# A change to a kernel

A Trainium2 kernel in Tile. Each change is traced through the code before it is run; then its result is given, and at the end why.

## The inputs

From the reference program:

~~~python
kernel_name = 'mk_gps_d2_gnn_r8_e1eda8'
~~~

The reference program's inputs, by name, type and shape:

~~~text
x: float32 [1250, 512]
src: int32 [20000]
dst: int32 [20000]
L0_gnn_W_self: float32 [512, 512]
L0_gnn_W_neigh: float32 [512, 512]
L0_gnn_bias: float32 [512]
L0_gnn_gamma: float32 [512]
L0_gnn_beta: float32 [512]
L0_mix_w: float32 [256, 512]
L0_mix_Wkqv: float32 [512, 1536]
L0_mix_bkqv: float32 [1536]
L0_mix_Wo: float32 [512, 512]
L0_mix_bo: float32 [512]
L0_mix_W1: float32 [512, 512]
L0_mix_b1: float32 [512]
L0_mix_W2: float32 [512, 512]
L0_mix_b2: float32 [512]
L0_mix_g1: float32 [512]
L0_mix_be1: float32 [512]
L0_mix_g2: float32 [512]
L0_mix_be2: float32 [512]
L0_ffn_r_w1: float32 [512, 128]
L0_ffn_r_b1: float32 [128]
L0_ffn_r_w2: float32 [128, 3]
L0_ffn_r_b2: float32 [3]
L0_ffn_wq0: float32 [512, 512]
L0_ffn_wk0: float32 [512, 512]
L0_ffn_wv0: float32 [512, 512]
L0_ffn_wo0: float32 [512, 512]
L0_ffn_wq1: float32 [512, 512]
L0_ffn_wk1: float32 [512, 256]
L0_ffn_wv1: float32 [512, 256]
L0_ffn_wo1: float32 [512, 512]
L0_ffn_wq2: float32 [512, 512]
L0_ffn_wk2: float32 [512, 64]
L0_ffn_wv2: float32 [512, 64]
L0_ffn_wo2: float32 [512, 512]
L1_gnn_eps: float32 []
L1_gnn_W1: float32 [512, 1024]
L1_gnn_b1: float32 [1024]
L1_gnn_g1: float32 [1024]
L1_gnn_be1: float32 [1024]
L1_gnn_W2: float32 [1024, 512]
L1_gnn_b2: float32 [512]
L1_gnn_g2: float32 [512]
L1_gnn_be2: float32 [512]
L1_mix_W_in: float32 [512, 512]
L1_mix_b_in: float32 [512]
L1_mix_Wq: float32 [64, 32]
L1_mix_Wk: float32 [64, 32]
L1_mix_Wv: float32 [64, 64]
L1_mix_W_out: float32 [512, 512]
L1_mix_b_out: float32 [512]
L1_ffn_W_router: float32 [512, 32]
L1_ffn_b_router: float32 [32]
L1_ffn_W_up: float32 [8, 512, 1365]
L1_ffn_b_up: float32 [8, 1365]
L1_ffn_W_down: float32 [32, 1365, 512]
L1_ffn_b_down: float32 [32, 512]
~~~

## The kernel

This version passes the check below. Parts that the changes do not touch are left out, as marked.

~~~python
from contextlib import ExitStack
import concourse.bass as bass
import concourse.tile as tile
from concourse import mybir
from concourse.masks import make_identity
from concourse._compat import with_exitstack
F32 = mybir.dt.float32
BF16 = mybir.dt.bfloat16
I16 = mybir.dt.int16
I32 = mybir.dt.int32
U32 = mybir.dt.uint32
AF = mybir.ActivationFunctionType
ALU = mybir.AluOpType
AX = mybir.AxisListType
PSUM = bass.MemoryType.PSUM
DRAM = bass.MemoryType.DRAM
N = 1250
E = 20000
D = 512
P = 128
TP = 125
NT = N // TP
EC = E // TP
ND = D // P
HEADS = 8
DH = 64
FM = 256
NE = 32
NG = 8
CAP = N // NE
FF = 1365
NF = 11
FT = FF - (NF - 1) * P
SL = 32
CH = EC // NT
SLACK = 3
HN = N // 2
PACK = 4096
CHUNKS = [range(max(0, CH * t - SLACK), min(EC, CH * (t + 1) + SLACK)) for t in range(NT)]
TILES = [[t for t in range(NT) if c in CHUNKS[t]] for c in range(EC)]
assert max(len(c) for c in CHUNKS) * TP < PACK
BLOCKS = [(0, 4), (4, 4), (8, 2)]
VEC = {}
# ... lines 44 to 49 left out
NVEC = sum(w for _, w in VEC.values())
ROWS = {n: i for i, n in enumerate(("gnn_bias", "gnn_gamma", "gnn_beta", "mix_bv", "mix_bo", "mix_b2"))}
@with_exitstack
def kernel_body(ctx: ExitStack, tc: tile.TileContext, t, out):
    nc = tc.nc
    cons = ctx.enter_context(tc.tile_pool(name="cons", bufs=1))
    small = ctx.enter_context(tc.tile_pool(name="small", bufs=4))
    resp = ctx.enter_context(tc.tile_pool(name="resp", bufs=1))
    dramp = ctx.enter_context(tc.tile_pool(name="dramp", bufs=1, space=DRAM))
    w8 = tc.alloc_tile_pool(name="w8", bufs=4)
    xr = resp.tile([TP, NT, D], F32, name="xr")
    for i in range(NT):
        nc.gpsimd.dma_start(xr[:, i, :], t["x"][i * TP:(i + 1) * TP, :])
    early = tc.alloc_tile_pool(name="early", bufs=1)
    ident = cons.tile([P, P], F32, name="ident")
    make_identity(nc, ident)
    ones = cons.tile([P, P], F32, name="ones")
    nc.vector.memset(ones, 1.0)
    neghalf = early.tile([P, FM], F32, name="neghalf")
    nc.vector.memset(neghalf, -0.5)
    eps5 = cons.tile([P, 1], F32, name="eps5")
    nc.vector.memset(eps5, 1e-5)
    iota = early.tile([P, N + 3], I16, name="iota")
    nc.gpsimd.iota(iota, pattern=[[1, N + 3]], base=0, channel_multiplier=0, allow_small_or_imprecise_dtypes=True)
    vec = cons.tile([P, NVEC], F32, name="vec")
    nc.sync.dma_start(vec, t["vec"])
    misc = cons.tile([P, 36], F32, name="misc")
    nc.sync.dma_start(misc, t["misc"].to_broadcast([P, 36]))
    edges = early.tile([TP, 2, EC], F32, name="edges")
    smod = early.tile([TP, EC], F32, name="smod")
    sval = early.tile([TP, EC], F32, name="sval")
    near = early.tile([1, 1], I32, name="near")
    wr = cons.tile([P, ND, NE], F32, name="wr")
    nc.sync.dma_start(wr, t["W_router"].rearrange("(k p) n -> p k n", p=P))
    def v_(name, c, p=P):
        a = VEC[name][0] + c
        return vec[:p, a:a + 1]
    def load_w(ap, name):
        w = w8.tile([P, ND, D], F32, name=name, tag="w8")
        nc.sync.dma_start(w, ap.rearrange("(k p) n -> p k n", p=P))
        return w
    def row(pool, name, tag="row"):
        r = pool.tile([TP, D], F32, name=name, tag=tag)
        nc.sync.dma_start(r, t["rows"][ROWS[name]:ROWS[name] + 1, :].to_broadcast([TP, D]))
        return r
    def stats(src, tiles):
        mv = small.tile([TP, NT, 2], F32, name="mv")
        rs = small.tile([TP, NT], F32, name="rs")
        a, b = tiles[0], tiles[-1] + 1
        for i in tiles:
            st = small.tile([TP, 6], F32, name="st")
            nc.vector.bn_stats(st, src(i))
            nc.vector.bn_aggr(mv[:, i, :], st)
        nc.scalar.activation(rs[:, a:b], mv[:, a:b, 1], AF.Sqrt, bias=eps5[:TP])
        nc.vector.reciprocal(rs[:, a:b], rs[:, a:b])
        return mv, rs
    def norm(dst, src, mv, rs, i):
        nc.vector.tensor_scalar(dst, src, mv[:, i, 0:1], rs[:, i:i + 1], ALU.subtract, ALU.mult)
    def to_T(psum, src, tiles, put):
        for c in range(ND):
            ps = psum.tile([P, 512], F32, name="ps_t", tag="mm")
            for j, i in enumerate(tiles):
                nc.tensor.transpose(ps[:, j * TP:(j + 1) * TP], src(i)[:, c * P:(c + 1) * P], ident[:TP, :TP])
            put(c, ps[:, :len(tiles) * TP])
    def mm_T(psum, w, xT, nk, m, width, put):
        ps = psum.tile([P, 512], F32, name="ps_f", tag="mm")
        for k in range(nk):
            nc.tensor.matmul(ps[:, :width], w(k)[:, m * P:(m + 1) * P], xT(k), start=k == 0, stop=k == nk - 1)
        put(ps[:, :width])
    def mm_N(psum, terms, put, width=D):
        ps = psum.tile([TP, 512], F32, name="ps_n", tag="mm")
        for k, (a, b) in enumerate(terms):
            nc.tensor.matmul(ps[:, :width], a, b, start=k == 0, stop=k == len(terms) - 1)
        put(ps[:, :width])
    def tiles_of(b):
        return list(range(b[0], b[0] + b[1]))
    def span(b):
        return slice(b[0] * TP, (b[0] + b[1]) * TP)
    with ExitStack() as l0:
        bigp = l0.enter_context(tc.tile_pool(name="l0big", bufs=1))
        xn = bigp.tile([TP, NT, D], F32, name="xn")
        mv, rs = stats(lambda i: xr[:, i, :], range(NT))
        for i in range(NT):
            norm(xn[:, i, :], xr[:, i, :], mv, rs, i)
        with tc.tile_pool(name="ed", bufs=1) as ed, tc.tile_pool(name="edps", bufs=1, space=PSUM) as edps:
            eidx = ed.tile([EC // 2, 2, 2, TP], I32, name="eidx")
            for j, n in enumerate(("src", "dst")):
                nc.gpsimd.dma_start(eidx[:, j, :, :], t[n].rearrange("(h c e) -> c h e", h=2, e=TP))
            eflt = ed.tile([EC // 2, 4, TP], F32, name="eflt")
            nc.vector.tensor_copy(eflt, eidx.rearrange("c j h e -> c (j h) e"))
            ps = edps.tile([P, 4, EC // 2], F32, name="ps_e")
# ... lines 141 to 146 left out
            step = ed.tile([TP, 11, CH], F32, name="step")
            nc.gpsimd.iota(step, pattern=[[TP, 11], [0, CH]], base=0, channel_multiplier=0, allow_small_or_imprecise_dtypes=True)
            step = step.rearrange("p a b -> p (a b)")
            over = ed.tile([TP, EC], F32, name="over")
# ... lines 151 to 153 left out
            under = ed.tile([TP, EC], F32, name="under")
# ... lines 155 to 158 left out
            bad = small.tile([TP, 1], F32, name="bad")
            nc.vector.tensor_reduce(bad, over, AX.X, ALU.add)
            ps = edps.tile([P, 512], F32, name="ps_b")
            nc.tensor.matmul(ps[:1, 0:1], bad, ones[:TP, 0:1], start=True, stop=True)
            nc.vector.tensor_scalar(near, ps[:1, 0:1], 0.0, None, ALU.is_equal)
        with ExitStack() as mx:
            big = mx.enter_context(tc.tile_pool(name="mxbig", bufs=1))
            blk = mx.enter_context(tc.tile_pool(name="mxblk", bufs=2))
            psum = mx.enter_context(tc.tile_pool(name="mxps", bufs=8, space=PSUM))
            wk = load_w(t["mix_Wkqv"][:, 0:D], "wk")
            wT = big.tile([P, ND, FM], F32, name="wT")
# ... lines 170 to 176 left out
            x2T = big.tile([P, ND, N], F32, name="x2T")
            mv2, rs2 = stats(lambda i: xn[:, i, :], range(NT))
            for b in BLOCKS:
                x2 = blk.tile([TP, 4, D], F32, name="x2")
                for i in tiles_of(b):
                    norm(x2[:, i - b[0], :], xn[:, i, :], mv2, rs2, i)
                def put(c, ps):
                    nc.vector.tensor_scalar(x2T[:, c, span(b)], ps, v_("mix_g1", c), v_("mix_be1", c), ALU.mult, ALU.add)
                to_T(psum, lambda i: x2[:, i - b[0], :], tiles_of(b), put)
            kp = big.tile([TP, NT, FM], F32, name="kp")
            qpT = big.tile([P, 2, N], F32, name="qpT")
            vn = big.tile([TP, NT, D], F32, name="vn")
            def project(w, bias, b):
                a = blk.tile([P, ND, 500], F32, name="kq")
                a2 = blk.tile([P, ND, 500], F32, name="kq2")
                width = b[1] * TP
                for m in range(ND):
                    def put(ps):
                        nc.vector.tensor_scalar(a[:, m, :width], ps, v_(bias, m), None, ALU.add)
                        nc.scalar.activation(a2[:, m, :width], ps, AF.Square, bias=v_(bias, m))
                    mm_T(psum, lambda k: w[:, k, :], lambda k: x2T[:, k, span(b)], ND, m, width, put)
                return a, a2
# ... lines 199 to 215 left out
            for b in BLOCKS:
                qT, q2T = project(wq, "mix_bq", b)
                width = b[1] * TP
                for m in range(2):
                    ps = psum.tile([P, 512], F32, name="ps_q", tag="mm")
# ... lines 221 to 226 left out
            ksum = big.tile([P, 2, P], F32, name="ksum")
            kv = big.tile([P, 2, D], F32, name="kv")
            for m in range(2):
                ps = psum.tile([P, 512], F32, name="ps_ks", tag="mm")
# ... lines 231 to 233 left out
                ps = psum.tile([P, 512], F32, name="ps_kv", tag="mm")
# ... lines 235 to 239 left out
            for b in BLOCKS:
                width = b[1] * TP
                ps = psum.tile([P, 512], F32, name="ps_d", tag="mm")
                for m in range(2):
                    nc.tensor.matmul(ps[:, :width], ksum[:, m, :], qpT[:, m, span(b)], start=m == 0, stop=m == 1)
                rd = blk.tile([P, 500], F32, name="rd")
                nc.vector.tensor_scalar(rd[:, :width], ps[:, :width], 1e-8, None, ALU.add)
                nc.vector.reciprocal(rd[:, :width], rd[:, :width])
                yT = blk.tile([P, ND, 500], F32, name="yT", tag="kq")
# ... lines 249 to 260 left out
            for b in BLOCKS:
                width = b[1] * TP
                h = blk.tile([TP, 4, D], F32, name="h", tag="x2")
                hT = blk.tile([P, ND, 500], F32, name="hT", tag="kq2")
                for i in tiles_of(b):
                    norm(h[:, i - b[0], :], vn[:, i, :], mv3, rs3, i)
                def put(c, ps):
                    nc.vector.tensor_scalar(hT[:, c, :width], ps, v_("mix_g2", c), v_("mix_be2", c), ALU.mult, ALU.add)
                to_T(psum, lambda i: h[:, i - b[0], :], tiles_of(b), put)
                gT = blk.tile([P, ND, 500], F32, name="gT", tag="kq")
# ... lines 271 to 275 left out
                for i in tiles_of(b):
                    s = slice((i - b[0]) * TP, (i - b[0] + 1) * TP)
                    nc.gpsimd.tensor_tensor(vn[:, i, :], vn[:, i, :], b2, ALU.add)
                    def put(ps):
                        nc.vector.tensor_add(vn[:, i, :], ps, vn[:, i, :])
                        nc.gpsimd.tensor_tensor(xr[:, i, :], xr[:, i, :], vn[:, i, :], ALU.add)
                    mm_N(psum, [(gT[:, k, s], w2[:, k, :]) for k in range(ND)], put)
        atp = tc.alloc_tile_pool(name="atp", bufs=1, side="right")
        AT = atp.tile([TP, NT, N], F32, name="AT")
# ... lines 285 to 287 left out
        with tc.If(flag == 1) as cmp:
            with tc.tile_pool(name="ohs", bufs=32) as oh, tc.tile_pool(name="dec", bufs=2) as dec, \
                    tc.tile_pool(name="ohps", bufs=2, space=PSUM) as ohps, tc.tile_pool(name="otps", bufs=4, space=PSUM) as otps:
                rows_of = {}
                def one_hot(c):
                    os = oh.tile([TP, HN], BF16, name="os")
                    nc.vector.tensor_scalar(os, iota[:TP, :HN], smod[:, c:c + 1], sval[:, c:c + 1], ALU.is_equal, ALU.mult)
                    a, n = TILES[c][0] * TP, len(TILES[c])
                    od = oh.tile([TP, 2 * TP + 3], BF16, name="od")
                    nc.vector.tensor_scalar(
                        od[:, :n * TP + 3], iota[:TP, a:a + n * TP + 3], edges[:, 1, c:c + 1], None, ALU.is_equal
                    )
                    return os, od
                for d in range(NT):
                    ps = ohps.tile([P, 2, 512], F32, name="ps_a")
# ... lines 303 to 311 left out
                    A = dec.tile([TP, N], F32, name="A")
                    for n, (x, y) in enumerate(((0, 313), (313, HN))):
                        v, lo, hi = ps[:TP, n, :y - x], A[:, x:y], A[:, HN + x:HN + y]
                        nc.vector.tensor_scalar(hi, v, -0.34 * PACK, 1.0 / PACK, ALU.add, ALU.mult)
                        nc.vector.tensor_scalar(hi, hi, 12582912.0, 12582912.0, ALU.add, ALU.subtract)
                        nc.vector.scalar_tensor_tensor(lo, hi, -float(PACK), v, op0=ALU.mult, op1=ALU.add)
                    for b in BLOCKS:
                        pt = otps.tile([TP, 4, TP], F32, name="ps_at")
                        for i in tiles_of(b):
                            nc.tensor.transpose(pt[:, i - b[0], :], A[:, i * TP:(i + 1) * TP], ident[:TP, :TP])
                        nc.scalar.copy(AT[:, b[0]:b[0] + b[1], d * TP:(d + 1) * TP], pt[:, :b[1], :])
        with cmp.Else():
            with tc.tile_pool(name="oh", bufs=6) as oh, tc.tile_pool(name="ohpg", bufs=2, space=PSUM) as ohps:
                for q in range(NT // 2):
                    pss = [ohps.tile([TP, 3, 512], F32, name=f"ps_a{j}", bufs=1) for j in range(2)]
                    for c in range(EC):
                        os = oh.tile([TP, 2 * TP], BF16, name="osg")
                        od = oh.tile([TP, N], BF16, name="odg")
                        nc.vector.tensor_scalar(
                            os, iota[:TP, q * 2 * TP:(q + 1) * 2 * TP], edges[:, 0, c:c + 1], None, ALU.is_equal
                        )
                        nc.vector.tensor_scalar(od, iota[:TP, :N], edges[:, 1, c:c + 1], None, ALU.is_equal)
                        for j in range(2):
                            for n, b in enumerate(BLOCKS):
                                nc.tensor.matmul(
                                    pss[j][:, n, :b[1] * TP], os[:, j * TP:(j + 1) * TP], od[:, span(b)],
                                    start=c == 0, stop=c == EC - 1,
                                )
                    for j in range(2):
                        for n, b in enumerate(BLOCKS):
                            nc.scalar.copy(AT[:, 2 * q + j, span(b)], pss[j][:, n, :b[1] * TP])
        with ExitStack() as gn:
            big = gn.enter_context(tc.tile_pool(name="gnbig", bufs=1))
            blk = gn.enter_context(tc.tile_pool(name="gnblk", bufs=2))
            psum = gn.enter_context(tc.tile_pool(name="gnps", bufs=8, space=PSUM))
# ... lines 347 to 349 left out
            xnT = big.tile([P, ND, N], F32, name="xnT")
            for b in BLOCKS:
                to_T(psum, lambda i: xn[:, i, :], tiles_of(b), lambda c, ps: nc.any.tensor_copy(xnT[:, c, span(b)], ps))
            for b in BLOCKS:
                width = b[1] * TP
                ps = psum.tile([P, 512], F32, name="ps_g", tag="mm")
                for i in range(NT):
                    nc.tensor.matmul(ps[:, :width], ones[:TP, :], AT[:, i, span(b)], start=i == 0, stop=i == NT - 1)
                rdeg = blk.tile([P, 500], F32, name="rdeg")
                nc.vector.tensor_scalar(rdeg[:, :width], ps[:, :width], 1.0, None, ALU.max)
                nc.vector.reciprocal(rdeg[:, :width], rdeg[:, :width])
                nmT = blk.tile([P, ND, 500], F32, name="nmT")
                for m in range(ND):
                    mm_T(
                        psum, lambda k: xn[:, k, :], lambda k: AT[:, k, span(b)], NT, m, width,
                        lambda ps: nc.vector.tensor_mul(nmT[:, m, :width], ps, rdeg[:, :width]),
                    )
                h = blk.tile([TP, 4, D], F32, name="hg")
                for i in tiles_of(b):
                    s = slice((i - b[0]) * TP, (i - b[0] + 1) * TP)
                    mm_N(
                        psum,
# ... lines 372 to 382 left out
    early.release()
    with ExitStack() as at:
        qkv = at.enter_context(tc.tile_pool(name="qkv", bufs=1))
        qT = qkv.tile([P, ND, N], F32, name="qT")
        kT = qkv.tile([P, ND, N], F32, name="kT")
        vn = qkv.tile([TP, NT, D], F32, name="va")
        with ExitStack() as rt:
            big = rt.enter_context(tc.tile_pool(name="rtbig", bufs=1))
            tmp = rt.enter_context(tc.tile_pool(name="rttmp", bufs=2))
            psum = rt.enter_context(tc.tile_pool(name="rtps", bufs=8, space=PSUM))
            rw1 = big.tile([P, ND, P], F32, name="rw1")
            nc.sync.dma_start(rw1, t["r_w1"].rearrange("(k p) n -> p k n", p=P))
            rw2 = big.tile([P, 3], F32, name="rw2")
            nc.sync.dma_start(rw2, t["r_w2"])
            rowid = big.tile([P, ND], F32, name="rowid")
            nc.gpsimd.iota(rowid, pattern=[[P, ND]], base=0, channel_multiplier=1, allow_small_or_imprecise_dtypes=True)
            xaT = big.tile([P, ND, N], F32, name="xaT")
            mv, rs = stats(lambda i: xr[:, i, :], range(NT))
            for b in BLOCKS:
                xa = {i: tmp.tile([TP, D], F32, name="xa", bufs=6) for i in tiles_of(b)}
                for i in tiles_of(b):
                    norm(xa[i], xr[:, i, :], mv, rs, i)
                to_T(
                    psum, lambda i: xa[i], tiles_of(b),
                    lambda c, ps: nc.any.tensor_copy(xaT[:, c, span(b)], ps),
                )
            mean = big.tile([P, ND], F32, name="mean")
            nc.vector.tensor_reduce(mean, xaT, AX.X, ALU.add)
            nc.vector.tensor_scalar(mean, mean, 1.0 / N, None, ALU.mult)
            ps = psum.tile([P, 512], F32, name="ps_r", tag="mm")
            for k in range(ND):
                nc.tensor.matmul(ps[:, 0:1], rw1[:, k, :], mean[:, k:k + 1], start=k == 0, stop=k == ND - 1)
            hid = big.tile([P, 1], F32, name="hid")
            nc.scalar.activation(hid, ps[:, 0:1], AF.Relu, bias=v_("r_b1", 0))
            hidb = big.tile([P, P], F32, name="hidb")
            nc.vector.tensor_scalar(hidb, ones, hid, None, ALU.mult)
            ps = psum.tile([P, 512], F32, name="ps_l", tag="mm")
            nc.tensor.matmul(ps[:, 0:3], hidb, rw2, start=True, stop=True)
            lg = big.tile([P, 3], F32, name="lg")
            nc.vector.tensor_add(lg, ps[:, 0:3], misc[:, 0:3])
            top = big.tile([P, 1], F32, name="top")
            nc.vector.tensor_reduce(top, lg, AX.X, ALU.max)
            is_ = big.tile([P, 2], F32, name="is_")
            nc.vector.tensor_scalar(is_, lg[:, 0:2], top, None, ALU.is_equal)
            sel = big.tile([P, 2], F32, name="sel")
            nc.vector.tensor_scalar(sel[:, 0:1], is_[:, 0:1], -1.0, 1.0, ALU.mult, ALU.add)
            nc.vector.tensor_scalar(sel[:, 1:2], is_[:, 1:2], -1.0, 2.0, ALU.mult, ALU.add)
            pick = big.tile([P, 1], F32, name="pick")
            nc.vector.tensor_scalar(pick, sel[:, 0:1], sel[:, 1:2], float(D), ALU.mult, ALU.mult)
            rows = big.tile([P, ND], I32, name="rows")
            nc.vector.tensor_scalar(rows, rowid, pick, None, ALU.add)
            wa = {}
            for n in ("wq", "wk", "wv", "wo"):
                wa[n] = w8.tile([P, ND, D], F32, name="a_" + n, tag="w8")
                for k in range(ND):
                    nc.gpsimd.indirect_dma_start(
                        out=wa[n][:, k, :], out_offset=None, in_=t[n],
                        in_offset=bass.IndirectOffsetOnAxis(ap=rows[:, k:k + 1], axis=0),
                    )
            for n, dst in (("wk", kT), ("wq", qT)):
                for b in BLOCKS:
                    for m in range(ND):
                        mm_T(
                            psum, lambda k: wa[n][:, k, :], lambda k: xaT[:, k, span(b)], ND, m, b[1] * TP,
                            lambda ps: nc.any.tensor_copy(dst[:, m, span(b)], ps),
                        )
            for i in range(NT):
                mm_N(
                    psum, [(xaT[:, k, i * TP:(i + 1) * TP], wa["wv"][:, k, :]) for k in range(ND)],
                    lambda ps: nc.any.tensor_copy(vn[:, i, :], ps),
                )
        with ExitStack() as sm:
            pp = sm.enter_context(tc.tile_pool(name="pp", bufs=3))
            ptp = sm.enter_context(tc.tile_pool(name="ptp", bufs=2))
            psc = sm.enter_context(tc.tile_pool(name="psc", bufs=2, space=PSUM))
            ppt = sm.enter_context(tc.tile_pool(name="ppt", bufs=2, space=PSUM))
            SCALE = DH ** -0.5
            for h in range(HEADS):
                c, p0 = h // 2, (h % 2) * DH
                hp = slice(p0, p0 + DH)
                for g in range(NT // 2):
                    probs = []
                    for i in (2 * g, 2 * g + 1):
                        sc = psc.tile([TP, 3, 512], F32, name="sc")
                        for n, b in enumerate(BLOCKS):
                            nc.tensor.matmul(
                                sc[:, n, :b[1] * TP], qT[hp, c, i * TP:(i + 1) * TP], kT[hp, c, span(b)],
                                start=True, stop=True,
                            )
                        nm = small.tile([TP, 2], F32, name="nm")
                        nc.vector.tensor_reduce(nm[:, 0:1], sc[:, 0:2, :500], AX.XY, ALU.max, negate=True)
                        nc.vector.tensor_reduce(nm[:, 1:2], sc[:, 2, :250], AX.X, ALU.max, negate=True)
                        nb = small.tile([TP, 1], F32, name="nb")
                        nc.vector.tensor_scalar(nb, nm[:, 0:1], nm[:, 1:2], SCALE, ALU.min, ALU.mult)
                        pr = pp.tile([TP, N], F32, name="pr")
                        sums = small.tile([TP, 2], F32, name="sums")
                        nc.scalar.activation(
                            pr[:, 0:1000].rearrange("p (a b) -> p a b", a=2), sc[:, 0:2, :500], AF.Exp,
                            bias=nb, scale=SCALE, accum_out=sums[:, 0:1],
                        )
                        nc.scalar.activation(pr[:, 1000:N], sc[:, 2, :250], AF.Exp, bias=nb, scale=SCALE, accum_out=sums[:, 1:2])
                        ri = small.tile([TP, 1], F32, name="ri")
                        nc.vector.tensor_add(ri, sums[:, 0:1], sums[:, 1:2])
                        nc.vector.reciprocal(ri, ri)
                        nc.vector.tensor_scalar(pr, pr, ri, None, ALU.mult)
                        probs.append(pr)
                    pT = ptp.tile([TP, NT, 2 * TP], F32, name="pT")
                    for k in range(0, NT, 2):
                        ps = ppt.tile([P, 2, 2 * TP], F32, name="ps_p", tag="pt")
                        for kk in range(2):
                            for j in range(2):
                                nc.tensor.transpose(
                                    ps[:TP, kk, j * TP:(j + 1) * TP], probs[j][:, (k + kk) * TP:(k + kk + 1) * TP], ident[:TP, :TP]
                                )
                        nc.any.tensor_copy(pT[:, k:k + 2, :], ps[:TP])
                    ps = ppt.tile([P, 2, 2 * TP], F32, name="ps_o", tag="pt")
                    for k in range(NT):
                        nc.tensor.matmul(
                            ps[hp, 0, :], vn[:, k, h * DH:(h + 1) * DH], pT[:, k, :], start=k == 0, stop=k == NT - 1
                        )
                    nc.any.tensor_copy(qT[hp, c, g * 2 * TP:(g + 1) * 2 * TP], ps[hp, 0, :])
        with tc.tile_pool(name="aops", bufs=4, space=PSUM) as psum:
            for i in range(NT):
                mm_N(
                    psum, [(qT[:, k, i * TP:(i + 1) * TP], wa["wo"][:, k, :]) for k in range(ND)],
                    lambda ps: nc.vector.tensor_add(xr[:, i, :], ps, xr[:, i, :]),
                )
    LOADS = [w for g in range(NG) for w in [("up", g)] + [("down", 4 * g + j) for j in range(4)]]
    FIRST, SECOND = 2, 4
    pools, expw = [], {}
    def load(n):
        while len(expw) < min(n, len(LOADS)):
            k = len(expw)
            pool = pools[0 if k % (FIRST + SECOND) < FIRST else 1]
            kind, j = LOADS[k]
            w = pool.tile([P, NF * D], F32, name="expw", tag="expw")
            if kind == "up":
                w = w[:, :ND * FF].rearrange("p (k f) -> p k f", k=ND)
                nc.sync.dma_start(w, t["W_up"][j].rearrange("(k p) f -> p k f", p=P))
            else:
                w = w.rearrange("p (k h) -> p k h", k=NF)
                nc.sync.dma_start(w, t["W_down"][j].rearrange("(k p) h -> p k h", p=P))
            expw[kind, j] = w
    with ExitStack() as l1:
        bigp = l1.enter_context(tc.tile_pool(name="l1big", bufs=1))
        psum = l1.enter_context(tc.tile_pool(name="l1ps", bufs=8, space=PSUM))
        xT = bigp.tile([P, ND, N], F32, name="xT")
        hT = bigp.tile([P, ND, N], F32, name="hT1")
        with tc.tile_pool(name="xn3p", bufs=1) as xp:
            xn = xp.tile([TP, NT, D], F32, name="xn3")
            mv, rs = stats(lambda i: xr[:, i, :], range(NT))
            w1 = [load_w(t["l1_W1"][:, j * D:(j + 1) * D], f"l1w1{j}") for j in range(2)]
            w2 = [load_w(t["l1_W2"][j * D:(j + 1) * D, :], f"l1w2{j}") for j in range(2)]
            for b in BLOCKS:
                for i in tiles_of(b):
                    norm(xn[:, i, :], xr[:, i, :], mv, rs, i)
                to_T(psum, lambda i: xn[:, i, :], tiles_of(b), lambda c, ps: nc.any.tensor_copy(xT[:, c, span(b)], ps))
            eps1 = small.tile([P, 1], F32, name="eps1")
            nc.vector.tensor_scalar(eps1, misc[:, 35:36], 1.0, None, ALU.add)
            for b in BLOCKS:
                for m in range(ND):
                    mm_T(
                        psum, lambda k: xn[:, k, :], lambda k: AT[:, k, span(b)], NT, m, b[1] * TP,
                        lambda ps: nc.vector.scalar_tensor_tensor(
                            hT[:, m, span(b)], xT[:, m, span(b)], eps1, ps, op0=ALU.mult, op1=ALU.add
                        ),
                    )
        atp.release()
        pools.append(ctx.enter_context(tc.tile_pool(name="expa", bufs=FIRST, side="right", reuse_waits="tile")))
        load(FIRST)
        def batch_norm_relu(dst, z, g, be):
            st = small.tile([P, 3, 6], F32, name="bst")
            for n, b in enumerate(BLOCKS):
                nc.vector.bn_stats(st[:, n, :], z[:, span(b)])
            mv = small.tile([P, 2], F32, name="bmv")
            nc.vector.bn_aggr(mv, st)
            sc = small.tile([P, 2], F32, name="bsc")
            nc.scalar.activation(sc[:, 0:1], mv[:, 1:2], AF.Sqrt, bias=eps5)
            nc.vector.reciprocal(sc[:, 0:1], sc[:, 0:1])
            nc.vector.tensor_mul(sc[:, 0:1], sc[:, 0:1], g)
            nc.vector.tensor_scalar(dst, z, mv[:, 0:1], sc[:, 0:1], ALU.subtract, ALU.mult)
            nc.scalar.activation(dst, dst, AF.Relu, bias=be)
        zp = l1.enter_context(tc.tile_pool(name="zp", bufs=1))
        zT = zp.tile([P, 2 * ND, N], F32, name="zT")
        for m in range(2 * ND):
            for b in BLOCKS:
                mm_T(
                    psum, lambda k: w1[m // ND][:, k, :], lambda k: hT[:, k, span(b)], ND, m % ND, b[1] * TP,
                    lambda ps: nc.scalar.activation(zT[:, m, span(b)], ps, AF.Identity, bias=v_("b1", m)),
                )
            batch_norm_relu(zT[:, m, :], zT[:, m, :], v_("g1", m), v_("be1", m))
        gT = hT
        for m in range(ND):
            for b in BLOCKS:
                mm_T(
                    psum, lambda k: w2[k // ND][:, k % ND, :], lambda k: zT[:, k, span(b)], 2 * ND, m, b[1] * TP,
                    lambda ps: nc.scalar.activation(gT[:, m, span(b)], ps, AF.Identity, bias=v_("b2", m)),
                )
            batch_norm_relu(gT[:, m, :], gT[:, m, :], v_("g2", m), v_("be2", m))
            nc.gpsimd.tensor_tensor(gT[:, m, :], gT[:, m, :], xT[:, m, :], ALU.add)
        with ExitStack() as sa:
            big = sa.enter_context(tc.tile_pool(name="sabig", bufs=1))
            blk = sa.enter_context(tc.tile_pool(name="sablk", bufs=2))
            win = load_w(t["l1_W_in"], "win")
            wout = load_w(t["l1_W_out"], "wout")
            bq = big.tile([P, 2 * SL], F32, name="bq")
            bk = big.tile([P, 2 * SL], F32, name="bk")
            bvv = big.tile([P, P], F32, name="bvv")
            for w, n, width in ((bq, "l1_Wq", SL), (bk, "l1_Wk", SL), (bvv, "l1_Wv", DH)):
                nc.vector.memset(w, 0.0)
                for j in range(2):
                    nc.sync.dma_start(w[j * DH:(j + 1) * DH, j * width:(j + 1) * width], t[n])
            xmT = zT[:, 0:ND, :]
            kn = zT[:TP, ND:2 * ND, :].rearrange("p a b -> p (a b)")[:, :NT * 2 * P].rearrange("p (a b) -> p a b", a=NT)
            qsT, kes = xT[:, 0:2, :], xT[:, 2:4, :]
            for b in BLOCKS:
                for m in range(ND):
                    mm_T(
# ... lines 601 to 603 left out
            rsum = big.tile([P, 2], F32, name="rsum")
            for j in range(2):
                ke = kes[:, j, :]
                for b in BLOCKS:
                    ps = psum.tile([P, 512], F32, name="ps_k", tag="mm")
# ... lines 609 to 613 left out
                nm = small.tile([P, 1], F32, name="knm")
                nc.vector.tensor_reduce(nm, ke, AX.X, ALU.max, negate=True)
                nc.scalar.activation(ke, ke, AF.Exp, bias=nm, accum_out=rsum[:, j:j + 1])
                for b in BLOCKS:
                    ps = psum.tile([TP, 512], F32, name="ps_kt", tag="mm")
# ... lines 619 to 624 left out
            vn = big.tile([TP, NT, D], F32, name="vs")
            for i in range(NT):
                s = slice(i * TP, (i + 1) * TP)
                pq = psum.tile([TP, 8, SL], F32, name="ps_q1", tag="mm")
                pv = psum.tile([TP, 512], F32, name="ps_v1", tag="mm")
# ... lines 630 to 634 left out
                mq = small.tile([TP, 8, 1], F32, name="mq")
                nc.vector.tensor_reduce(mq[:, :, 0], pq, AX.X, ALU.max)
                qe = blk.tile([TP, 8, SL], F32, name="qe")
# ... lines 638 to 642 left out
                ps = psum.tile([P, 2, TP], F32, name="ps_qt", tag="mm")
# ... lines 644 to 646 left out
            kvb = big.tile([P, 2, 256], F32, name="kvb")
            nc.vector.memset(kvb, 0.0)
            for j in range(2):
                ps = psum.tile([P, 512], F32, name="ps_kv1", tag="mm")
# ... lines 651 to 657 left out
            for b in BLOCKS:
                width = b[1] * TP
                qkvT = w8.tile([P, ND, D], F32, name="qkvT", tag="w8")
                for m in range(ND):
                    j, r = m // 2, slice((m % 2) * DH, (m % 2 + 1) * DH)
                    ps = psum.tile([P, 512], F32, name="ps_qk", tag="mm")
# ... lines 664 to 674 left out
                for i in tiles_of(b):
                    ps = psum.tile([TP, 512], F32, name="ps_x", tag="mm")
# ... lines 677 to 681 left out
    pools.append(ctx.enter_context(tc.tile_pool(name="expb", bufs=SECOND, reuse_waits="tile")))
    psum = ctx.enter_context(tc.tile_pool(name="mops", bufs=8, space=PSUM))
    load(FIRST + SECOND)
    moe = ctx.enter_context(tc.tile_pool(name="moe", bufs=1))
    sidx = moe.tile([40, NE], I32, name="sidx")
    pgat = moe.tile([P, NE // 2], F32, name="pgat")
    gidx = moe.tile([P, NE // 2], I32, name="gidx")
    xd = dramp.tile([N, D], F32, name="xd")
    with ExitStack() as ro:
        big = ro.enter_context(tc.tile_pool(name="robig", bufs=1))
        blk = ro.enter_context(tc.tile_pool(name="roblk", bufs=2))
        xf = xr
        pT = big.tile([NE, N], F32, name="probT")
        mv, rs = stats(lambda i: xr[:, i, :], range(NT))
        for b in BLOCKS:
            xfT = blk.tile([P, ND, 500], F32, name="xfT")
# ... lines 698 to 704 left out
            ps2 = psum.tile([NE, 512], F32, name="ps_pt", tag="mm")
            for i in tiles_of(b):
                s = slice((i - b[0]) * TP, (i - b[0] + 1) * TP)
                pr = small.tile([TP, NE], F32, name="rpr")
# ... lines 709 to 712 left out
                nm = small.tile([TP, 1], F32, name="rnm")
                nc.vector.tensor_reduce(nm, pr, AX.X, ALU.max, negate=True)
                su = small.tile([TP, 1], F32, name="rsu")
# ... lines 716 to 720 left out
        top = big.tile([NE, 40], F32, name="topv")
        tix = big.tile([NE, 40], U32, name="topi")
# ... lines 723 to 727 left out
        lay = big.tile([NE, 2, P], F32, name="lay")
# ... lines 729 to 732 left out
        ps = psum.tile([P, 2, NE // 2, 2], F32, name="ps_lay", tag="mm")
# ... lines 734 to 740 left out
    tokp = ctx.enter_context(tc.tile_pool(name="tokp", bufs=2))
    onep = ctx.enter_context(tc.tile_pool(name="onep", bufs=4))
    def tokens(g):
        tT = tokp.tile([P, ND, 4, CAP], F32, name="tT")
        for a in range(2):
            tok = tokp.tile([P, D], F32, name="tok")
# ... lines 747 to 750 left out
            ps = psum.tile([P, ND, 2, 64], F32, name="ps_tok", tag="mm")
# ... lines 752 to 756 left out
    for g in range(NG):
        tT = tokens(g)
        wu = expw["up", g]
        act = tokp.tile([P, NF, 4 * CAP], F32, name="act")
        nc.gpsimd.memset(act[64:, NF - 1, :], 1.0)
        for f in range(NF):
            fw = P if f < NF - 1 else FT
            ps = psum.tile([P, 512], F32, name="ps_up", tag="mm")
# ... lines 765 to 771 left out
        for a in range(2):
            pair = 2 * g + a
            wgt = onep.tile([P, D], F32, name="wgt")
            ps = psum.tile([P, 512], F32, name="ps_dn", tag="mm")
# ... lines 776 to 782 left out
            for j in range(2):
# ... lines 784 to 788 left out
                )
def _layout(np, a):
    f = np.float32
    def cols(v):
        v = np.asarray(v, f).reshape(-1)
        return v.reshape(-1, P).T
# ... lines 795 to 809 left out
    down[:, FF] = a["L1_ffn_b_down"]
    def heads(n):
        ws = [np.asarray(a[f"L0_ffn_{n}{i}"]) for i in range(3)]
        ws = [np.repeat(w.reshape(D, -1, DH), D // w.shape[1], axis=1).reshape(D, D) for w in ws]
        return np.concatenate(ws)
# ... lines 815 to 830 left out
def kernel(**inputs):
# ... lines 832 to 836 left out
    for name, a in _layout(np, inputs).items():
        a = np.ascontiguousarray(a)
        arrays[f"in_{name}"] = a
        aps[name] = nc.dram_tensor(f"in_{name}", a.shape, mybir.dt.from_np(a.dtype), kind="ExternalInput").ap()
    out = nc.dram_tensor("out_x", (N, D), F32, kind="ExternalOutput").ap()
# ... lines 842 to 846 left out
~~~

## The check

Each version is built for the chip and then run in the instruction-level simulator with its race detector on. The run must end, and the outputs must be finite and agree with the reference within bounds. A version can fail by a data race, a semaphore race, a deadlock, NaN or inf, wrong values, a read of memory that it has not written, or a refusal by the build. The simulator fills memory that was never written with NaN and refuses most reads of bytes that still belong to an earlier tile. Tile gives a tile its slot at its first write; tiles of one tag take their slots in the order in which the code first writes them, while other ready work may be reordered; a deadlock over slots is found when the kernel is built. The race detector takes semaphore waits and drains, with what follows from them, as order. Queue order serves between TensorE's matmuls and transposes, except in the row-tile case below; on another engine it does not order a compute instruction's write after an earlier compute instruction's read, whatever the distance. It also counts as data races, when nothing orders them, two engines on one PSUM bank and 32-partition quadrant, reads included; two matmuls from different row tiles of one tiling mode into one bank and quadrant; and two Pool instructions in which different Q7 cores both read or both write the same 16 partitions, the cores being counted from each operand's start partition. A wait on an engine's compute instruction covers its earlier compute instructions. Most reads of SBUF or PSUM bytes last written under another tensor's name are refused, padding included.

## Change 1, to the kernel above

~~~diff
--- before.py
+++ after.py
@@ -57,6 +57,7 @@
     resp = ctx.enter_context(tc.tile_pool(name="resp", bufs=1))
     dramp = ctx.enter_context(tc.tile_pool(name="dramp", bufs=1, space=DRAM))
     w8 = tc.alloc_tile_pool(name="w8", bufs=4)
+    atd = dramp.tile([N, N], F32, name="atd")
     xr = resp.tile([TP, NT, D], F32, name="xr")
     for i in range(NT):
         nc.gpsimd.dma_start(xr[:, i, :], t["x"][i * TP:(i + 1) * TP, :])
@@ -380,6 +381,9 @@
                     nc.vector.tensor_mul(hi, hi, gg)
                     nc.gpsimd.tensor_tensor(hi, hi, ge, ALU.add)
                     nc.gpsimd.tensor_tensor(xr[:, i, :], xr[:, i, :], hi, ALU.add)
+        for i in range(NT):
+            nc.sync.dma_start(atd[i * TP:(i + 1) * TP, :], AT[:, i, :])
+        atp.release()
     early.release()
     with ExitStack() as at:
         qkv = at.enter_context(tc.tile_pool(name="qkv", bufs=1))
@@ -439,68 +443,127 @@
                         out=wa[n][:, k, :], out_offset=None, in_=t[n],
                         in_offset=bass.IndirectOffsetOnAxis(ap=rows[:, k:k + 1], axis=0),
                     )
+            SCALE = DH ** -0.5
             for n, dst in (("wk", kT), ("wq", qT)):
                 for b in BLOCKS:
                     for m in range(ND):
-                        mm_T(
-                            psum, lambda k: wa[n][:, k, :], lambda k: xaT[:, k, span(b)], ND, m, b[1] * TP,
-                            lambda ps: nc.any.tensor_copy(dst[:, m, span(b)], ps),
-                        )
+                        def put(ps):
+                            if n == "wq":
+                                nc.scalar.activation(dst[:, m, span(b)], ps, AF.Copy, scale=SCALE)
+                            else:
+                                nc.any.tensor_copy(dst[:, m, span(b)], ps)
+                        mm_T(psum, lambda k: wa[n][:, k, :], lambda k: xaT[:, k, span(b)], ND, m, b[1] * TP, put)
             for i in range(NT):
                 mm_N(
                     psum, [(xaT[:, k, i * TP:(i + 1) * TP], wa["wv"][:, k, :]) for k in range(ND)],
                     lambda ps: nc.any.tensor_copy(vn[:, i, :], ps),
                 )
         with ExitStack() as sm:
-            pp = sm.enter_context(tc.tile_pool(name="pp", bufs=3))
-            ptp = sm.enter_context(tc.tile_pool(name="ptp", bufs=2))
-            psc = sm.enter_context(tc.tile_pool(name="psc", bufs=2, space=PSUM))
+            pp = sm.enter_context(tc.tile_pool(name="pp", bufs=8))
+            ptp = sm.enter_context(tc.tile_pool(name="ptp", bufs=4))
+            nrm = sm.enter_context(tc.tile_pool(name="nrm", bufs=2))
+            psc = sm.enter_context(tc.tile_pool(name="psc", bufs=1, space=PSUM))
             ppt = sm.enter_context(tc.tile_pool(name="ppt", bufs=2, space=PSUM))
-            SCALE = DH ** -0.5
-            for h in range(HEADS):
-                c, p0 = h // 2, (h % 2) * DH
-                hp = slice(p0, p0 + DH)
-                for g in range(NT // 2):
-                    probs = []
-                    for i in (2 * g, 2 * g + 1):
-                        sc = psc.tile([TP, 3, 512], F32, name="sc")
-                        for n, b in enumerate(BLOCKS):
+            ppo = sm.enter_context(tc.tile_pool(name="ppo", bufs=1, space=PSUM))
+            W = 2560
+            E1 = N - 2 * 512
+            PIECES = ((0, 0, 512), (1, E1, E1 + 512), (0, 512, 1024), (1, E1 + 512, N), (1, 0, E1), (0, 1024, N))
+            OFF = (0, W - N)
+            G = NT // 2
+            steps = [(g, c) for g in range(G) for c in range(HEADS // 2)]
+            live = {}
+            class Step:
+                def __init__(self, g, c):
+                    self.g, self.c = g, c
+                    self.sums = small.tile([TP, 2, 2], F32, name="sums")
+                    self.pr = {}
+                    self.pT = [None, None]
+            def half(n, j):
+                new, mid, old = (live.get(n - i) for i in range(3))
+                if new:
+                    i = 2 * new.g + j
+                    sc = psc.tile([TP, W], F32, name="sc")
+                def score(pieces):
+                    if not new:
+                        return
+                    for e, a, b in pieces:
+                        r = slice(e * DH, (e + 1) * DH)
+                        nc.tensor.matmul(
+                            sc[:, OFF[e] + a:OFF[e] + b], qT[r, new.c, i * TP:(i + 1) * TP], kT[r, new.c, a:b],
+                            start=True, stop=True,
+                        )
+                if mid:
+                    pT = mid.pT[j] = ptp.tile([TP, NT, 2 * TP], F32, name="pT")
+                def turn(k):
+                    if not mid:
+                        return None
+                    ps = ppt.tile([P, 2, 2 * TP], F32, name="ps_p", tag="pt")
+                    for kk in range(2):
+                        for q in range(2):
+                            nc.tensor.transpose(
+                                ps[:TP, kk, q * TP:(q + 1) * TP],
+                                mid.pr[q, j][:, (2 * k + kk) * TP:(2 * k + kk + 1) * TP], ident[:TP, :TP],
+                            )
+                    return ps
+                def put(copy, k, ps):
+                    if mid:
+                        copy(pT[:, 2 * k:2 * k + 2, :], ps[:TP])
+                def value(ks):
+                    if not old:
+                        return
+                    if ks[0] == 0 and not j:
+                        old.o = ppo.tile([P, 2 * TP], F32, name="ps_o")
+                    for k in (5 * j + x for x in ks):
+                        for e in range(2):
+                            h = 2 * old.c + e
                             nc.tensor.matmul(
-                                sc[:, n, :b[1] * TP], qT[hp, c, i * TP:(i + 1) * TP], kT[hp, c, span(b)],
-                                start=True, stop=True,
+                                old.o[e * DH:(e + 1) * DH, :], vn[:, k, h * DH:(h + 1) * DH], old.pT[e][:, k, :],
+                                start=k == 0, stop=k == NT - 1,
                             )
-                        nm = small.tile([TP, 2], F32, name="nm")
-                        nc.vector.tensor_reduce(nm[:, 0:1], sc[:, 0:2, :500], AX.XY, ALU.max, negate=True)
-                        nc.vector.tensor_reduce(nm[:, 1:2], sc[:, 2, :250], AX.X, ALU.max, negate=True)
-                        nb = small.tile([TP, 1], F32, name="nb")
-                        nc.vector.tensor_scalar(nb, nm[:, 0:1], nm[:, 1:2], SCALE, ALU.min, ALU.mult)
-                        pr = pp.tile([TP, N], F32, name="pr")
-                        sums = small.tile([TP, 2], F32, name="sums")
-                        nc.scalar.activation(
-                            pr[:, 0:1000].rearrange("p (a b) -> p a b", a=2), sc[:, 0:2, :500], AF.Exp,
-                            bias=nb, scale=SCALE, accum_out=sums[:, 0:1],
-                        )
-                        nc.scalar.activation(pr[:, 1000:N], sc[:, 2, :250], AF.Exp, bias=nb, scale=SCALE, accum_out=sums[:, 1:2])
-                        ri = small.tile([TP, 1], F32, name="ri")
-                        nc.vector.tensor_add(ri, sums[:, 0:1], sums[:, 1:2])
-                        nc.vector.reciprocal(ri, ri)
-                        nc.vector.tensor_scalar(pr, pr, ri, None, ALU.mult)
-                        probs.append(pr)
-                    pT = ptp.tile([TP, NT, 2 * TP], F32, name="pT")
-                    for k in range(0, NT, 2):
-                        ps = ppt.tile([P, 2, 2 * TP], F32, name="ps_p", tag="pt")
-                        for kk in range(2):
-                            for j in range(2):
-                                nc.tensor.transpose(
-                                    ps[:TP, kk, j * TP:(j + 1) * TP], probs[j][:, (k + kk) * TP:(k + kk + 1) * TP], ident[:TP, :TP]
-                                )
-                        nc.any.tensor_copy(pT[:, k:k + 2, :], ps[:TP])
-                    ps = ppt.tile([P, 2, 2 * TP], F32, name="ps_o", tag="pt")
-                    for k in range(NT):
-                        nc.tensor.matmul(
-                            ps[hp, 0, :], vn[:, k, h * DH:(h + 1) * DH], pT[:, k, :], start=k == 0, stop=k == NT - 1
-                        )
-                    nc.any.tensor_copy(qT[hp, c, g * 2 * TP:(g + 1) * 2 * TP], ps[hp, 0, :])
+                def softmax(e):
+                    pr = new.pr[j, e] = pp.tile([TP, N], F32, name="pr")
+                    nc.scalar.activation(
+                        pr, sc[:, OFF[e]:OFF[e] + N], AF.Exp, bias=nm[:, e:e + 1], accum_out=new.sums[:, j, e:e + 1]
+                    )
+                score(PIECES[:5])
+                if new:
+                    nc.scalar.copy(small.tile([TP, 1], F32, name="fence"), sc[:, OFF[1]:OFF[1] + 1])
+                put(nc.scalar.copy, 0, turn(0))
+                put(nc.scalar.copy, 1, turn(1))
+                score(PIECES[5:])
+                if new:
+                    nm = small.tile([TP, 2], F32, name="nm")
+                    for e in (1, 0):
+                        nc.vector.tensor_reduce(nm[:, e:e + 1], sc[:, OFF[e]:OFF[e] + N], AX.X, ALU.max, negate=True)
+                        softmax(e)
+                value((0,))
+                put(nc.vector.tensor_copy, 2, turn(2))
+                value((1, 2, 3))
+                put(nc.vector.tensor_copy, 3, turn(3))
+                value((4,))
+                put(nc.vector.tensor_copy, 4, turn(4))
+                if old and j == 0:
+                    rs = nrm.tile([TP, 2, 2], F32, name="rsm")
+                    nc.vector.reciprocal(rs, old.sums)
+                    ps = ppt.tile([P, 2, 2 * TP], F32, name="ps_rs", tag="pt")
+                    for q in range(2):
+                        for e in range(2):
+                            rb = nrm.tile([TP, DH], F32, name="rb", bufs=4)
+                            nc.vector.tensor_scalar(rb, ones[:TP, :DH], rs[:, q, e:e + 1], None, ALU.mult)
+                            nc.tensor.matmul(
+                                ps[e * DH:(e + 1) * DH, 0, q * TP:(q + 1) * TP], rb, ident[:TP, :TP], start=True, stop=True
+                            )
+                    old.rT = nrm.tile([P, 2 * TP], F32, name="rT")
+                    nc.scalar.copy(old.rT, ps[:, 0, :])
+                if old and j == 1:
+                    nc.vector.tensor_mul(qT[:, old.c, old.g * 2 * TP:(old.g + 1) * 2 * TP], old.o, old.rT)
+            with tc.manual_schedule(engines={mybir.EngineType.PE, mybir.EngineType.Activation, mybir.EngineType.DVE}):
+                for n in range(len(steps) + 2):
+                    if n < len(steps):
+                        live[n] = Step(*steps[n])
+                    for j in range(2):
+                        half(n, j)
+                    live.pop(n - 2, None)
         with tc.tile_pool(name="aops", bufs=4, space=PSUM) as psum:
             for i in range(NT):
                 mm_N(
@@ -528,6 +591,10 @@
         psum = l1.enter_context(tc.tile_pool(name="l1ps", bufs=8, space=PSUM))
         xT = bigp.tile([P, ND, N], F32, name="xT")
         hT = bigp.tile([P, ND, N], F32, name="hT1")
+        atp = tc.alloc_tile_pool(name="atp2", bufs=1, side="right")
+        AT = atp.tile([TP, NT, N], F32, name="AT1")
+        for i in range(NT):
+            nc.sync.dma_start(AT[:, i, :], atd[i * TP:(i + 1) * TP, :])
         with tc.tile_pool(name="xn3p", bufs=1) as xp:
             xn = xp.tile([TP, NT, D], F32, name="xn3")
             mv, rs = stats(lambda i: xr[:, i, :], range(NT))
~~~

### Trace

1. The hunks in order.
- Hunk 1: new DRAM tile `atd` [1250, 1250] f32 in `dramp`.
- Hunk 2: `AT` is stored to `atd` by ten DMAs; `atp.release()` follows, before `early.release()`.
- Hunk 3a: `SCALE` is folded into the `qT` evacuation (ScalarE Copy).
- Hunk 3b: attention becomes a three-stage pipeline under `tc.manual_schedule` (PE, ACT, DVE). PSUM: `sc` [125, 2560] bufs 1, tag `pt` bufs 2, `ps_o` bufs 1. SBUF: `pr` 8, `pT` 4, `nrm`; `small` tags `sums`, `nm`, `fence`.
- Hunk 4: pool `atp2`, tile `AT1` reloaded from `atd`; the later `atp.release()` now frees `atp2`.

2. AT round trip. The stores read all ten `AT[:, i, :]`, written in both branches, and cover every row of `atd`. The loads read the same slices of the same pool tile, so Tile tracks the dependency. Layer 1 reads the rebound `AT`. Closed by the ten loads.

3. Scale. `AF.Copy, scale=SCALE` takes an immediate; `put` runs inside the loop iteration, so `n`, `dst` are current. exp(s·SCALE − max) is unchanged, with `bias=nm` the negated max of scaled scores.

4. Space. PSUM: 2560×4 = 10240 B = 5 banks; `pt` 2×250×4 = 2000 B, one bank each, 2 banks; `ps_o` 1000 B, 1 bank. Total 8 of 8. SBUF in this phase: `pr` 40000, `pT` 40000, `qT`+`kT`+`va` 60480, `xr` 20480, `w8` 32768, `nrm` about 3100: about 197000 B plus `cons` and `small` (`vec` width left out). AT's 50000 B are gone. Against about 212992 B, the margin exceeds 5 KiB. Layer 1 holds the same tiles as before.

5. Score pieces. E1 = 226, OFF = (0, 1310). Columns and banks, in issue order:
- P0 (e=0): 0–512, bank 0
- P1 (e=1): 1536–2048, bank 3
- P2 (e=0): 512–1024, bank 1
- P3 (e=1): 2048–2560, bank 4
- P4 (e=1): 1310–1536, bank 2
- P5 (e=0): 1024–1250, bank 2

Each stays inside one bank; both heads are fully covered; columns 1250–1310 are never read. All are single start/stop matmuls, so P5 clearing bank 2's bits leaves P4's data intact.

6. Is bank 2 written from two row tiles without order? P4 has K=64 operands at partition 64, P5 at partition 0: different row tiles, one bank, all quadrants. The Trainium skill (PSUM) says different row tiles may not access one bank at once and software must synchronise them; queue order does not serve. With no drain or barrier between the two in this kernel, an ordering chain must pass through another engine.

7. The chain. `nc.scalar.copy(fence, sc[:, OFF[1]:OFF[1] + 1])` reads column 1310, written by P4, so ACT waits on P4. P5 writes the same bank of the same tile; Tile serialises a same-bank pair of two engines within a tensor, so P5 waits on that ACT read. P4 → fence → P5 is ordered by semaphores in every half, including n=0 where `turn` emits nothing. For mid halves the copies of `turn(0)`, `turn(1)` follow the fence on ACT. The fence reads bank 2 while P4 is done and a wait on P4 covers P0–P3. Next half: bank 2 is written by P4 (e=1) after the earlier P5 (e=0); the `sc` slot is reused only after release, which follows the reduce and exp of e=0, which waited on P5. The fence line closes the suspicion.

8. Readers of `sc`. Order: reduce(1) DVE banks 2–4, exp(1) ACT banks 2–4, reduce(0) DVE banks 0–2, exp(0). Exp(1) and reduce(0) share bank 2, read against read on two engines; the same bank tracker serialises them within `sc`. `nm` is assigned in `half` before `softmax` runs. Multi-bank PSUM reads occur already (`sc[:, 0:2, :500]`); 1250 elements is below ScalarE's 4K PSUM limit.

9. Indices. `pr[j, e]` is query tile 2g+j, head e. `turn` in half j reads `mid.pr[q, j]`: both query tiles, head j, into `pT[j]`; k=0..4 with kk covers key tiles 0–9. `value`: j=0 runs k=0–4, j=1 runs k=5–9, on `old.pT[e]`, both completed in step n−1. The two groups write partitions 0–63 and 64–127 of one bank: different quadrants, so each `start` clears only its own bits. K=125 from partition 0, one row tile. No other tile shares that bank between halves.

10. Normalisation. `rb[t, d] = rs[t, q, e]`; `rb.T @ ident` gives out[d, t] = 1/sum for query t. Four writes cover `ps[:, 0, :]` fully, 128 × 250; the copy reads only that. `old.o * old.rT` has one PSUM input. `qT[:, c, g·250…]` is overwritten at step n+2; only step n's scores read those columns. Values match.

11. Slots under fixed order.
- `pr`: step n takes four (slots 0–3, then 4–7 at n=1); step 2 reuses step 0's, read in step 1. Free.
- `pT`: step s's two are written in s+1, read to the end of s+2. During s+2 those of s+1 are written: four live. In s+3 half 0 the first put needs s's slot, last read by `value((4,))` in s+2 half 1, earlier on PE. Four suffice.
- `sums`: written in n, read in n+2 half 0; three live of 4.
- `pt`: per half, five `turn` tiles plus `ps_rs`; each is copied before the tile two later is written. `turn(1)` then P5 on PE needs only the fence, which precedes those copies on ACT. `turn(2)` waits on ACT copy 0, issued before exp. `turn(4)` waits on DVE put 2, behind reduce(0), which needs P5 and exp(1), all earlier. No cycle.
- `sc`: next half's P0 waits on exp(0), which depends only on earlier PE work.
- `ps_o`: next write at n+1 half 0 waits on `tensor_mul`, last on DVE in half 1, whose inputs precede it.
- `rb` four of 4, `rT`, `rsm` two, `nm`, `fence` four: all short-lived.

12. Ends of the loop. n=0: scores only. n=20: new is None, mid=19, old=18. n=21: old=19 only; `turn` returns None, `put` skips. `live.pop(n - 2)` follows use. All 20 steps finish. The Trainium skill does not say what `manual_schedule` does beyond its name; the written order is consistent on all three engines.

13. Weighing. No fault is certain. The riskiest new access is P5 into bank 2 after P4 from another row tile; it is closed by the `fence` copy, which P5 waits on through bank tracking. Residual risks are a race if that wait is by address only, and SBUF space. The forecast is a pass.

Verdict before the run: it passes the check (chance of passing: 66 in 100).

### Result

The version passed the check. It also gave the right result on a Trainium2 chip.

## Why change 1 passed

A near version failed with a data race:

~~~text
PsumBankConflict: PSUM bank conflict (core 0): PE WRITE(sc_11506) and the earlier PE WRITE(sc_11506) both use PSUM bank 2, partitions 0-31, and nothing orders them: the earlier instruction is PE instruction #1956 and engine PE is only synchronized with PE instructions through #1954. PSUM collision: two Tensor Engine matmuls from different row tiles (stationary operands at SBUF partitions 64 and 0, tiling mode 64x128) write the same PSUM bank quadrant (partitions 0-124 and 0-124) without ordering. The PE array runs different row tiles of one tiling mode concurrently; on trn2 this is NRT error 1004 (PSUM_COLLISION) at 4 or more fp32 columns per matmul and silently wrong sums at 1-2 columns.
[cut]
~~~

From that version to this one:

~~~diff
--- before.py
+++ after.py
@@ -466,6 +466,8 @@
             ppt = sm.enter_context(tc.tile_pool(name="ppt", bufs=2, space=PSUM))
             ppo = sm.enter_context(tc.tile_pool(name="ppo", bufs=1, space=PSUM))
-            KB = 250
-            PIECES = ((0, 0, 2), (1, 0, 1), (1, 1, 2), (0, 2, 2), (1, 3, 2), (0, 4, 1))
+            W = 2560
+            E1 = N - 2 * 512
+            PIECES = ((0, 0, 512), (1, E1, E1 + 512), (0, 512, 1024), (1, E1 + 512, N), (1, 0, E1), (0, 1024, N))
+            OFF = (0, W - N)
             G = NT // 2
             steps = [(g, c) for g in range(G) for c in range(HEADS // 2)]
@@ -481,10 +483,13 @@
                 if new:
                     i = 2 * new.g + j
-                    sc = psc.tile([TP, 10, 256], F32, name="sc")
-                    for e, p, m in PIECES:
+                    sc = psc.tile([TP, W], F32, name="sc")
+                def score(pieces):
+                    if not new:
+                        return
+                    for e, a, b in pieces:
                         r = slice(e * DH, (e + 1) * DH)
                         nc.tensor.matmul(
-                            sc[:, 5 * e + p:5 * e + p + m, :KB], qT[r, new.c, i * TP:(i + 1) * TP],
-                            kT[r, new.c, p * KB:(p + m) * KB].rearrange("p (a b) -> p a b", b=KB), start=True, stop=True,
+                            sc[:, OFF[e] + a:OFF[e] + b], qT[r, new.c, i * TP:(i + 1) * TP], kT[r, new.c, a:b],
+                            start=True, stop=True,
                         )
                 if mid:
@@ -519,22 +524,23 @@
                     pr = new.pr[j, e] = pp.tile([TP, N], F32, name="pr")
                     nc.scalar.activation(
-                        pr.rearrange("p (a b) -> p a b", b=KB), sc[:, 5 * e:5 * e + 5, :KB], AF.Exp, bias=nm[:, e:e + 1],
-                        accum_out=new.sums[:, j, e:e + 1],
-                    )
-                p0 = turn(0)
-                put(nc.scalar.copy, 0, p0)
-                p1 = turn(1)
-                put(nc.scalar.copy, 1, p1)
+                        pr, sc[:, OFF[e]:OFF[e] + N], AF.Exp, bias=nm[:, e:e + 1], accum_out=new.sums[:, j, e:e + 1]
+                    )
+                score(PIECES[:5])
+                if new:
+                    nc.scalar.copy(small.tile([TP, 1], F32, name="fence"), sc[:, OFF[1]:OFF[1] + 1])
+                put(nc.scalar.copy, 0, turn(0))
+                put(nc.scalar.copy, 1, turn(1))
+                score(PIECES[5:])
                 if new:
                     nm = small.tile([TP, 2], F32, name="nm")
-                    for e in range(2):
-                        nc.vector.tensor_reduce(nm[:, e:e + 1], sc[:, 5 * e:5 * e + 5, :KB], AX.XY, ALU.max, negate=True)
+                    for e in (1, 0):
+                        nc.vector.tensor_reduce(nm[:, e:e + 1], sc[:, OFF[e]:OFF[e] + N], AX.X, ALU.max, negate=True)
                         softmax(e)
-                value((0, 1))
+                value((0,))
                 put(nc.vector.tensor_copy, 2, turn(2))
-                value((2, 3))
+                value((1, 2, 3))
                 put(nc.vector.tensor_copy, 3, turn(3))
                 value((4,))
-                put(nc.scalar.copy, 4, turn(4))
+                put(nc.vector.tensor_copy, 4, turn(4))
                 if old and j == 0:
                     rs = nrm.tile([TP, 2, 2], F32, name="rsm")
~~~

The weakest place is PSUM bank 2 of `sc`, the one bank that both heads write. Piece `(1, 0, E1)` fills columns 1310–1536 from operands at partition 64; piece `(0, 1024, N)` fills columns 1024–1250 from operands at partition 0. The Trainium skill (PSUM — Partial Sum Buffer) states that different row tiles may not use one bank at once and that software must order them; the message says the same.

The near version had `sc` as `[TP, 10, 256]`, two 1024 B slots per bank, so bank 2 held slot 4, from `(0, 4, 1)`, and slot 5, from `(1, 0, 1)`. All six matmuls were issued in one loop with no other engine between them. The message names bank 2 and stationary operands at partitions 64 and 0; in one `sc` tile only that pair fits.

This version splits the issue into `score(PIECES[:5])` and `score(PIECES[5:])`, with `nc.scalar.copy(small.tile([TP, 1], F32, name="fence"), sc[:, OFF[1]:OFF[1] + 1])` between them. The copy reads column 1310, so ScalarE waits for the partition-64 matmul, and Tile holds the later same-bank write behind that read. Removing the `fence` copy alone was not run. The kernel before the change kept one head per `sc` tile, so no bank was written from two row tiles within one tile.

The trace in hindsight. One detail is false: step 11 counts `ps_rs` in every half, but `if old and j == 0` makes it in half 0 alone; no conclusion changes. Steps 5 to 7 decided it: the bank map put P4 and P5 in bank 2, and the chain through the `fence` copy ordered them. Step 7 rested on Tile's same-bank ordering inside `tc.manual_schedule`, which step 12 marked as not described; step 4 left out the width of `vec`. The pass settles the doubts of step 13: the race detector found P5 ordered, and SBUF and all 8 PSUM banks fit. It also settles the slot counts of step 11.

To carry over. When matmuls with K=64 operands at partitions 0 and 64 are packed into one PSUM tile, map each output to its bank. For any bank and 32-partition quadrant written from both row tiles in one tiling mode, find the semaphore wait that orders the second write after the first (here through the other engine's instruction that waits on the first write and that the second write waits on), or an explicit drain or barrier between the two.
